# Masked multi-head attention with output projection, residual and layer normalisation

A Trainium2 kernel in raw Bass, and a series of changes to it. Each change is traced through the code, then its result is given.

The kernel processes 128 sequences in 32 groups of four, with a Python-unrolled `beginning()` and `ending()` on the compute and sync queues around a `step` that runs mostly inside `Fori`. The tensor engine forms the q, k and v projections, the scores, the context and the output product, using high and low float32r halves for the projections. The vector engine masks, finds maxima, turns 32 by 32 blocks and computes statistics; the scalar engine rounds, exponentiates and evacuates PSUM; gpsimd builds mask biases and normalises. The sync engine loads `x` whole, for the residual and the first matmul transposes, and as `x_blocks` for `turn_x`, and moves the probabilities through DRAM to finish their transpose. All ordering between engines and DMAs is by explicit counting semaphores, with the helper `past` waiting for item n to be finished and emitting no wait when its constant count is zero or less.

## The inputs

The reference program's inputs, by name, type and shape:

~~~text
x: float32 [128, 128, 384]
adj: bool [128, 128, 128]
L0_gnn_Wq: float32 [384, 384]
L0_gnn_bq: float32 [384]
L0_gnn_Wk: float32 [384, 384]
L0_gnn_bk: float32 [384]
L0_gnn_Wv: float32 [384, 384]
L0_gnn_bv: float32 [384]
L0_gnn_Wf: float32 [384, 384]
L0_gnn_bf: float32 [384]
~~~

## The kernel

This version passes the check below.

~~~python
from contextlib import ExitStack
import concourse.bass as bass
from concourse import mybir
ALU = mybir.AluOpType
ACT = mybir.ActivationFunctionType
AX = mybir.AxisListType
F32 = mybir.dt.float32
F32R = mybir.dt.float32r
U8 = mybir.dt.uint8
P = 128
BATCH = 128
SEQ = 128
HID = 384
HEADS = 6
HEAD = HID // HEADS
KC = HID // P
MATS = HEADS // 2
GROUP = 4
GTOK = GROUP * SEQ
GROUPS = BATCH // GROUP
LAST = GROUPS - 1
TURN = 2
BANK = 512
BLK = 32
BLOCKS = SEQ // BLK
MASKED = -9000000000000000.0
LOWEST = -3.0e38
SCALE = 1.0 / HEAD ** 0.5
EPS = 1e-5
RING = TURN * GROUP
BY_MATMUL = TURN * GROUP
BY_VECTOR = tuple(range(BATCH - 5, BATCH))
TURNED_HERE = (BATCH - 2, BATCH - 1)
TURNS = GROUPS // TURN - 1
QK_JOBS = [("q", 0), ("k", 0), ("q", 1), ("k", 1), ("k", 2), ("q", 2)]
CTX_BANKS = (0, 3, 1, 4)
NJ = len(QK_JOBS)
HALF = NJ // 2
WARM_UPS = (10, 4)
DMA = 16
def real(g, count=GROUPS):
    return not isinstance(g, int) or 0 <= g < count
def past(eng, sem, n, per=1):
    value = (n + 1) * per
    if isinstance(value, int) and value <= 0:
        return
    eng.wait_ge(sem, value)
def run_steps(eng, step, first=0, turns=TURNS):
    for g in range(first, TURN):
        step(g // TURN, g % TURN)
    with eng.Fori(1, turns) as i:
        for c in range(TURN):
            step(i, c)
    for g in range(turns * TURN, LAST):
        step(g // TURN, g % TURN)
def attention_block(nc, x, adj, wq, bq, wk, bk, wv, bv, wf, bf, out):
    ctx = ExitStack()
    with ctx:
        def sb(name, shape, dt=F32):
            return ctx.enter_context(nc.sbuf_tensor(name, shape, dt))
        def sem(name):
            return ctx.enter_context(nc.semaphore(name))
        x_in = sb("x_in", [P, RING, HID])
        x_bias = sb("x_bias", [P, RING, HID])
        x_blocks = sb("x_blocks", [P, TURN, KC, GROUP * BLOCKS, BLK])
        xT = sb("xT", [P, GROUP, KC, SEQ])
        xT_hi = sb("xT_hi", [P, TURN, KC, GTOK], F32R)
        xT_lo = sb("xT_lo", [P, TURN, KC, GTOK], F32R)
        w_hi = {m: sb(f"w{m}_hi", [P, KC, HID], F32R) for m in "qkvf"}
        w_lo = {m: sb(f"w{m}_lo", [P, KC, HID], F32R) for m in "qkvf"}
        qT = sb("qT", [P, TURN, MATS, GTOK])
        kT = sb("kT", [P, TURN, MATS, GTOK])
        v_sb = sb("v_sb", [P, RING, HID])
        adj_u8 = sb("adj_u8", [P, TURN, GROUP, SEQ], U8)
        mask_bias = sb("mask_bias", [P, GROUP, SEQ])
        probs = sb("probs", [P, GROUP, HEADS, SEQ])
        row_max = sb("row_max", [P, GROUP, HEADS])
        neg_max = sb("neg_max", [P, GROUP, HEADS])
        row_sum = sb("row_sum", [P, GROUP, HEADS])
        inv_sum = sb("inv_sum", [P, GROUP, HEADS])
        p_turned = sb("p_turned", [P, 2, BLOCKS, HEADS, BLK])
        pT = sb("pT", [P, GROUP, BLOCKS, HEADS, BLK])
        p_out = nc.dram_tensor("p_out", (RING, P, HEADS * SEQ), F32).ap()
        cT_hi = sb("cT_hi", [P, GROUP, KC, SEQ], F32R)
        cT_lo = sb("cT_lo", [P, GROUP, KC, SEQ], F32R)
        y_sb = sb("y_sb", [P, GROUP, HID])
        w_raw = {"q": y_sb[:, 0:KC, :]}
        for m, later in (("v", probs[:, 0:2, :, :].rearrange("p e h k -> p (e h k)")),
                         ("k", probs[:, 2:4, :, :].rearrange("p e h k -> p (e h k)")),
                         ("f", pT[:, :, :, :, :].rearrange("p n a h j -> p (n a h j)"))):
            w_raw[m] = later[:, 0:KC * HID].rearrange("p (c n) -> p c n", n=HID)
        stats = sb("stats", [P, GROUP, 6])
        mean_var = sb("mean_var", [P, 3 * GROUP, 2])
        var_eps = sb("var_eps", [P, 3 * GROUP, 1])
        rstd = sb("rstd", [P, 3 * GROUP, 1])
        minus_half = sb("minus_half", [P, 1])
        ident = sb("ident", [P, P])
        bq_col = sb("bq_col", [P, KC])
        bk_col = sb("bk_col", [P, KC])
        bv_col = sb("bv_col", [P, KC])
        ones = sb("ones", [P, P])
        bv_rows = sb("bv_rows", [P, KC, HID])
        bf_row = sb("bf_row", [P, HID])
        bias_row = sb("bias_row", [P, HID])
        def ps(name, banks):
            return ctx.enter_context(nc.psum_tensor(name, [P, banks * BANK], F32))
        scores_ps = ps("scores_ps", 6)
        work_ps = [ps("work_ps0", 1), ps("work_ps1", 1)]
        def apart(eng):
            eng.nop(nofuse=True)
        def score_cols(e, h):
            tile = e * MATS + h // 2
            first = (h % 2 * MATS + tile // 4) * BANK + tile % 4 * SEQ
            return slice(first, first + SEQ)
        def ctx_bank(e):
            bank = CTX_BANKS[e]
            return scores_ps[:, bank * BANK:(bank + 1) * BANK]
        bias_bank = scores_ps[:, 5 * BANK:5 * BANK + HID]
        def stats_slot(e, n):
            late = n // GROUP - LAST + 2 if isinstance(n, int) else 0
            return max(late, 0) * GROUP + e
        def y_slot(e, n):
            if isinstance(n, int) and n >= LAST * GROUP:
                return qT[:, 0, :, :].rearrange("p m t -> p (m t)")[:, e * HID:(e + 1) * HID]
            if isinstance(n, int) and n >= (LAST - 1) * GROUP:
                return xT[:, e, :, :].rearrange("p k s -> p (k s)")
            return y_sb[:, e, :]
        def turned_bank(e, half):
            return work_ps[half] if e == GROUP - 1 else scores_ps[:, (2 + half * MATS) * BANK:(3 + half * MATS) * BANK]
        def tokens(e):
            return slice(e * SEQ, (e + 1) * SEQ)
        def chunks(ap):
            return ap[:, 0:HID].rearrange("p (c s) -> p c s", c=KC)
        def by_matmul(n):
            return isinstance(n, int) and n < BY_MATMUL
        def xT_bank(e):
            return scores_ps[:, e * BANK:(e + 1) * BANK]
        def xT_source(e, n):
            return chunks(xT_bank(e)) if by_matmul(n) else xT[:, e, :, :]
        x_loaded = [sem(f"x_loaded{n}") for n in range(RING)]
        x_blocks_loaded = [sem(f"x_blocks_loaded{n}") for n in range(TURN)]
        adj_loaded = [sem(f"adj_loaded{n}") for n in range(TURN)]
        y_stored = [sem(f"y_stored{n}") for n in range(GROUP)]
        p_stored = [sem(f"p_stored{n}") for n in range(2)]
        pT_landed = [sem(f"pT_landed{n}") for n in range(GROUP)]
        wf_loaded = sem("wf_loaded")
        w_part_loaded = {m: [sem(f"w{m}_loaded{k}") for k in range(KC)] for m in "qkv"}
        qk_biases_loaded = sem("qk_biases_loaded")
        vf_biases_loaded = sem("vf_biases_loaded")
        half_ready = sem("half_ready")
        ident_ready = sem("ident_ready")
        w_split = {m: sem(f"w{m}_split") for m in "qkvf"}
        w_hi_ready = {m: sem(f"w{m}_hi_ready") for m in "qkvf"}
        ones_ready = sem("ones_ready")
        bv_scaled = sem("bv_scaled")
        bias_mm = sem("bias_mm")
        bias_row_ready = sem("bias_row_ready")
        scores_done = sem("scores_done")
        pT_done = sem("pT_done")
        pT_copied = sem("pT_copied")
        v_done = sem("v_done")
        out_done = sem("out_done")
        qk_done = sem("qk_done")
        ctx_done = sem("ctx_done")
        xT_done = sem("xT_done")
        cT_split = sem("cT_split")
        xT_split = sem("xT_split")
        x_turned = sem("x_turned")
        blocks_turned = sem("blocks_turned")
        max_found = sem("max_found")
        max_negated = sem("max_negated")
        sum_inverted = sem("sum_inverted")
        y_added = sem("y_added")
        y_stats = sem("y_stats")
        y_aggr = sem("y_aggr")
        var_ready = sem("var_ready")
        cT_hi_ready = sem("cT_hi_ready")
        xT_hi_ready = sem("xT_hi_ready")
        exp_done = sem("exp_done")
        v_copied = sem("v_copied")
        qk_copied = sem("qk_copied")
        masked_ready = sem("masked_ready")
        x_biased = sem("x_biased")
        probs_ready = sem("probs_ready")
        rstd_ready = sem("rstd_ready")
        y_ready = sem("y_ready")
        last_y_ready = sem("last_y_ready")
        def first_of(i, c):
            return (TURN * i + c) * GROUP
        def load_weight_rows(eng, m, w, k):
            eng.dma_start(w_raw[m][:, k, :], w[k * P:(k + 1) * P, :]).then_inc(w_part_loaded[m][k], DMA)
        def load_weight_part(eng, m, w, k):
            cols = slice(k * P, (k + 1) * P)
            eng.dma_start(w_raw[m][:, :, cols], w[:, cols].rearrange("(c p) n -> p c n", p=P)
                          ).then_inc(w_part_loaded[m][k], DMA)
        def part(m, k):
            return (slice(k, k + 1), slice(0, HID)) if m == "v" else (slice(0, KC), slice(k * P, (k + 1) * P))
        def load_bias_column(eng, dst, b, loaded):
            eng.dma_start(dst[:, :], b.rearrange("(c p) -> p c", p=P), allow_slow_non_contiguous=True
                          ).then_inc(loaded, DMA)
        block = ctx.enter_context(nc.Block())
        @block.sync
        def _(sp):
            def load_x(n, slot):
                past(sp, x_biased, n - RING)
                if isinstance(n, int):
                    past(sp, xT_done, min(n - RING, BY_MATMUL - 1))
                sp.dma_start(x_in[:, slot, :], x[bass.ds(n, 1), :, :].rearrange("b p d -> p (b d)")
                             ).then_inc(x_loaded[slot], DMA)
            def load_x_blocks(i, c, moves):
                g, slot = TURN * i + c, c % TURN
                if moves[0] == 0:
                    past(sp, x_turned, (g - 2) * GROUP + GROUP - 1 - BY_MATMUL)
                rows = x[bass.ds(g * GROUP, GROUP), :, :].rearrange("n (a j) d -> j (n a) d", j=BLK)
                for m in moves:
                    k, b = m // BLOCKS, m % BLOCKS
                    first = k * P + b * BLK
                    sp.dma_start(x_blocks[b * BLK:(b + 1) * BLK, slot, k, :, :],
                                 rows[:, :, first:first + BLK]).then_inc(x_blocks_loaded[slot], DMA)
            def load_adj(i, c):
                g, slot = TURN * i + c, c % TURN
                past(sp, masked_ready, (g - 2) * GROUP + GROUP - 1)
                sp.dma_start(adj_u8[:, slot, :, :],
                             adj[bass.ds(g * 2 * (GROUP // 2), GROUP), :, :].rearrange("b q k -> q b k")
                             ).then_inc(adj_loaded[slot], DMA)
            def store_blocks(c, e, n):
                past(sp, blocks_turned, n)
                sp.dma_start(p_out[c * GROUP + e], p_turned[:, e % 2, :, :, :].rearrange("p b h j -> p (b h j)")
                             ).then_inc(p_stored[e % 2], DMA)
            def load_blocks(i, c, e, n):
                past(sp, p_stored[e % 2], 2 * (TURN * i + c) + e // 2, per=DMA)
                past(sp, ctx_done, n - GROUP)
                for b in range(BLOCKS):
                    sp.dma_start(pT[b * BLK:(b + 1) * BLK, e, :, :, :].rearrange("i a h j -> i a (h j)"),
                                 p_out[c * GROUP + e].rearrange("(a i) (b f) -> b i a f", a=BLOCKS, b=BLOCKS)[b]
                                 ).then_inc(pT_landed[e], DMA)
            def store_y(e, n):
                if isinstance(n, int) and n in BY_VECTOR:
                    sp.wait_ge(last_y_ready, BY_VECTOR.index(n) + 1)
                else:
                    past(sp, y_ready, n)
                sp.dma_start(out[bass.ds(n, 1), :, :].rearrange("b p d -> p (b d)"), y_slot(e, n)
                             ).then_inc(y_stored[e], DMA)
            def step(i, c):
                g, n = TURN * i + c, first_of(i, c)
                if real(g + 3) and not by_matmul(n + 3 * GROUP):
                    load_x_blocks(i, c + 3, range(0, 4))
                if real(g - 2):
                    for e in (2, 3):
                        store_y(e, n - 2 * GROUP + e)
                if real(g + 2):
                    load_adj(i, c + 2)
                if real(g + 1) and not by_matmul(n + GROUP):
                    for e in range(GROUP):
                        load_x(n + GROUP + e, (c + 1) % TURN * GROUP + e)
                if real(g):
                    store_blocks(c, 0, n)
                if real(g + 3) and not by_matmul(n + 3 * GROUP):
                    load_x_blocks(i, c + 3, range(4, 8))
                if real(g):
                    load_blocks(i, c, 0, n)
                    store_blocks(c, 1, n + 1)
                if real(g + 3) and not by_matmul(n + 3 * GROUP):
                    load_x_blocks(i, c + 3, range(8, 12))
                if real(g):
                    load_blocks(i, c, 1, n + 1)
                    for e in (2, 3):
                        store_blocks(c, e, n + e)
                        load_blocks(i, c, e, n + e)
                if real(g - 1):
                    for e in (0, 1):
                        store_y(e, n - GROUP + e)
            def beginning():
                load_x(0, 0)
                load_weight_rows(sp, "v", wv, 1)
                for n in range(1, GROUP):
                    load_x(n, n)
                load_weight_part(sp, "k", wk, 0)
                load_bias_column(sp, bq_col, bq, qk_biases_loaded)
                load_bias_column(sp, bk_col, bk, qk_biases_loaded)
                load_weight_part(sp, "k", wk, 1)
                load_weight_part(sp, "q", wq, 2)
                for n in range(GROUP, BY_MATMUL):
                    load_x(n, n)
                load_bias_column(sp, bv_col, bv, vf_biases_loaded)
                sp.dma_start(bf_row[:, :], bf.rearrange("(a n) -> a n", a=1).broadcast_to([P, HID])
                             ).then_inc(vf_biases_loaded, DMA)
                sp.dma_start(w_raw["f"][:, :, :], wf.rearrange("(c p) n -> p c n", p=P)).then_inc(wf_loaded, DMA)
            def ending():
                n = LAST * GROUP
                store_y(2, n - 2 * GROUP + 2)
                for e in (0, 1):
                    store_blocks(LAST % TURN, e, n + e)
                    load_blocks(LAST // TURN, LAST % TURN, e, n + e)
                store_y(3, n - 2 * GROUP + 3)
                for e in range(GROUP):
                    store_y(e, n - GROUP + e)
                for e in range(GROUP):
                    store_y(e, n + e)
            beginning()
            run_steps(sp, step, -2, TURNS - 1)
            ending()
            for slot in range(GROUP):
                sp.wait_ge(y_stored[slot], DMA * GROUPS)
        @block.tensor
        def _(pe):
            def split_product(dst, pairs, done, n_chunks=KC):
                for k in range(n_chunks):
                    s_hi, s_lo, m_hi, m_lo = pairs(k)
                    nc.tensor.matmul(dst, s_hi, m_hi, start=k == 0, stop=False)
                    nc.tensor.matmul(dst, s_hi, m_lo, start=False, stop=False)
                    last = nc.tensor.matmul(dst, s_lo, m_hi, start=False, stop=k == n_chunks - 1)
                last.then_inc(done, 1)
            def scores(i, c):
                g, n = TURN * i + c, first_of(i, c)
                past(pe, qk_copied, g, per=NJ)
                past(pe, y_added, n - GROUP - 1)
                if isinstance(g, int) and g == 0:
                    pe.wait_ge(xT_split, BY_MATMUL)
                for e in range(GROUP):
                    if isinstance(g, int) and g == 0 and e == 2:
                        pe.wait_ge(bias_row_ready, 1)
                    for h in range(HEADS):
                        rows = slice(h % 2 * HEAD, (h % 2 + 1) * HEAD)
                        last = nc.tensor.matmul(scores_ps[:, score_cols(e, h)], qT[rows, c, h // 2, tokens(e)],
                                                kT[rows, c, h // 2, tokens(e)], start=True, stop=True)
                    last.then_inc(scores_done, 1)
            def ctx_product(i, c, e):
                g, n = TURN * i + c, first_of(i, c) + e
                past(pe, v_copied, n)
                if isinstance(n, int) and n in TURNED_HERE:
                    pe.wait_ge(pT_copied, 2 * (TURNED_HERE.index(n) + 1))
                else:
                    past(pe, pT_landed[e], g, per=BLOCKS * DMA)
                if isinstance(g, int) and g == LAST:
                    past(pe, y_added, n - GROUP)
                else:
                    past(pe, max_found, first_of(i, c) + GROUP + max(e, 1) - (e == 3))
                dst = ctx_bank(e)
                for h in range(HEADS):
                    half = h % 2 * HEAD
                    last = nc.tensor.matmul(dst[half:half + HEAD, h // 2 * SEQ:(h // 2 + 1) * SEQ],
                                            v_sb[:, c % TURN * GROUP + e, h * HEAD:(h + 1) * HEAD],
                                            pT[:, e, :, h, :], start=True, stop=True)
                last.then_inc(ctx_done, 1)
            def out_product(e, n):
                if isinstance(n, int) and n == 0:
                    pe.wait_ge(w_split["f"], KC)
                pe.wait_ge(cT_split, n + 1)
                split_product(ctx_bank(e)[:, 0:HID], lambda k: (
                    cT_hi[:, e, k, :], cT_lo[:, e, k, :], w_hi["f"][:, k, :], w_lo["f"][:, k, :]), out_done)
            def qk_product(i, c, j):
                mat, m = QK_JOBS[j]
                g, n = TURN * i + c, first_of(i, c)
                if isinstance(g, int) and g == 0:
                    pe.wait_ge(w_split[mat], m + 1)
                past(pe, xT_split, n + GROUP - 1)
                if j < 2:
                    past(pe, v_copied, max(n - GROUP, 0) + 2 + j if isinstance(n, int) else n - GROUP + 2 + j)
                else:
                    past(pe, qk_copied, g * NJ + j - 2)
                split_product(work_ps[j % 2][:, :], lambda k: (
                    w_hi[mat][:, k, m * P:(m + 1) * P], w_lo[mat][:, k, m * P:(m + 1) * P],
                    xT_hi[:, c % TURN, k, :], xT_lo[:, c % TURN, k, :]), qk_done)
            def v_operands(c, e):
                return lambda k: (xT_hi[:, c % TURN, k, tokens(e)], xT_lo[:, c % TURN, k, tokens(e)],
                                  w_hi["v"][:, k, :], w_lo["v"][:, k, :])
            def v_product(i, c, e):
                g, n = TURN * i + c, first_of(i, c) + e
                past(pe, xT_split, n)
                if e >= 2:
                    past(pe, v_copied, n - 2)
                elif not isinstance(g, int) or g > 0:
                    past(pe, qk_copied, g * NJ + NJ - 2 + e)
                split_product(work_ps[e % 2][:, 0:HID], v_operands(c, e), v_done)
            def first_v():
                pe.wait_ge(xT_split, 1)
                dst = work_ps[0][:, 0:HID]
                for k in range(KC):
                    x_hi, x_lo, v_hi, v_lo = v_operands(0, 0)(k)
                    pe.wait_ge(w_split["v"], k + 1)
                    nc.tensor.matmul(dst, x_hi, v_hi, start=k == 0, stop=False)
                    nc.tensor.matmul(dst, x_hi, v_lo, start=False, stop=False)
                    last = nc.tensor.matmul(dst, x_lo, v_hi, start=False, stop=k == KC - 1)
                last.then_inc(v_done, 1)
            def transpose_x(n):
                pe.wait_ge(x_loaded[n], DMA)
                past(pe, xT_split, n - GROUP)
                for k in range(KC):
                    last = nc.tensor.transpose(xT_bank(n % GROUP)[:, k * SEQ:(k + 1) * SEQ],
                                               x_in[:, n, k * P:(k + 1) * P], ident[:, :])
                last.then_inc(xT_done, 1)
            def transpose_p(e, n):
                pe.wait_ge(probs_ready, n + 1)
                if e == GROUP - 1:
                    pe.wait_ge(v_copied, n + 1)
                for h in range(HEADS):
                    last = nc.tensor.transpose(turned_bank(e, h // MATS)[:, h % MATS * SEQ:(h % MATS + 1) * SEQ],
                                               probs[:, e, h, :], ident[:, :])
                last.then_inc(pT_done, 1)
            def warm_up(n):
                for _ in range(n):
                    nc.tensor.transpose(work_ps[1][:, 0:P], ident[:, :], ident[:, :])
            def bias_product():
                pe.wait_ge(bv_scaled, KC)
                pe.wait_ge(ones_ready, 1)
                nc.tensor.matmul(bias_bank, ones[:, :], bv_rows[:, KC - 1, :], start=True, stop=True
                                 ).then_inc(bias_mm, 1)
            def step(i, c):
                g, n = TURN * i + c, first_of(i, c)
                scores(i, c)
                for j in range(HALF):
                    qk_product(i, c + 1, j)
                if real(g - 1):
                    for e in range(GROUP):
                        ctx_product(i, c - 1, e)
                for j in range(HALF, NJ):
                    qk_product(i, c + 1, j)
                if real(g - 1):
                    for e in range(GROUP):
                        out_product(e, n - GROUP + e)
                if real(g + 1, LAST):
                    for e in range(GROUP):
                        v_product(i, c + 1, e)
            def ending():
                i, c, n = LAST // TURN, LAST % TURN, LAST * GROUP
                v_product(i, c, 0)
                scores(i, c)
                v_product(i, c, 1)
                for e in (0, 1):
                    ctx_product(i, c - 1, e)
                v_product(i, c, 2)
                for e in (2, 3):
                    ctx_product(i, c - 1, e)
                v_product(i, c, 3)
                for e in range(3):
                    out_product(e, n - GROUP + e)
                transpose_p(2, n + 2)
                out_product(3, n - GROUP + 3)
                transpose_p(3, n + 3)
                for e in range(GROUP):
                    ctx_product(i, c, e)
                for e in range(GROUP):
                    out_product(e, n + e)
            def beginning():
                pe.wait_ge(ident_ready, 2)
                warm_up(WARM_UPS[0])
                transpose_x(0)
                warm_up(WARM_UPS[1])
                transpose_x(1)
                first_v()
                transpose_x(2)
                v_product(0, 0, 1)
                transpose_x(3)
                v_product(0, 0, 2)
                v_product(0, 0, 3)
                for j in range(NJ):
                    qk_product(0, 0, j)
                    if j in (1, 3):
                        transpose_x(GROUP + j - 1)
                        transpose_x(GROUP + j)
                bias_product()
            beginning()
            run_steps(pe, step)
            ending()
        @block.vector
        def _(dve):
            def split_weight(m, k):
                chunk, cols = part(m, k)
                dve.wait_ge(w_hi_ready[m], k + 1)
                nc.vector.tensor_tensor(w_lo[m][:, chunk, cols], w_raw[m][:, chunk, cols],
                                        w_hi[m][:, chunk, cols].bitcast(F32), ALU.subtract).then_inc(w_split[m], 1)
            def round_last_ctx(e):
                n = (LAST - 1) * GROUP + e
                dve.wait_ge(ctx_done, n + 1)
                past(dve, out_done, n - GROUP)
                nc.vector.tensor_copy(cT_hi[:, e, :, :], chunks(ctx_bank(e))).then_inc(cT_hi_ready, 1)
            def split_ctx(e, n):
                dve.wait_ge(cT_hi_ready, n + 1)
                nc.vector.tensor_tensor(cT_lo[:, e, :, :], chunks(ctx_bank(e)), cT_hi[:, e, :, :].bitcast(F32),
                                        ALU.subtract).then_inc(cT_split, 1)
            def turn_x(i, c, e):
                g, n, slot = TURN * i + c, first_of(i, c) + e, c % TURN
                past(dve, x_blocks_loaded[slot], i + c // TURN - 1, per=KC * BLOCKS * DMA)
                past(dve, xT_split, n - GROUP)
                nc.vector.transpose(xT[:, e, :, :].rearrange("p k (a j) -> p k a j", a=BLOCKS),
                                    x_blocks[:, slot, :, e * BLOCKS:(e + 1) * BLOCKS, :]).then_inc(x_turned, 1)
            def split_x(c, e, n):
                par, tok = c % TURN, tokens(e)
                past(dve, xT_hi_ready, n)
                nc.vector.tensor_tensor(xT_lo[:, par, :, tok], xT_source(e, n),
                                        xT_hi[:, par, :, tok].bitcast(F32), ALU.subtract).then_inc(xT_split, 1)
            def mask_and_max(e, n):
                past(dve, scores_done, n if e == GROUP - 1 else n + 1)
                past(dve, masked_ready, n)
                past(dve, blocks_turned, n - GROUP)
                apart(dve)
                for h in range(HEADS):
                    last = nc.vector.tensor_tensor_reduce(
                        out=probs[:, e, h, :], in0=scores_ps[:, score_cols(e, h)], in1=mask_bias[:, e, :],
                        scale=SCALE, scalar=LOWEST, op0=ALU.add, op1=ALU.max,
                        accum_out=row_max[:, e, h:h + 1])
                last.then_inc(max_found, 1)
                past(dve, max_found, n)
                nc.vector.tensor_scalar(neg_max[:, e, :], row_max[:, e, :], -1.0, None, ALU.mult
                                        ).then_inc(max_negated, 1)
            def turn_blocks(i, c, e, n):
                past(dve, probs_ready, n)
                past(dve, p_stored[e % 2], 2 * (TURN * i + c) + e // 2 - 1, per=DMA)
                nc.vector.transpose(p_turned[:, e % 2, :, :, :].rearrange("p b h j -> p h b j"),
                                    probs[:, e, :, :].rearrange("p h (b k) -> p h b k", b=BLOCKS)
                                    ).then_inc(blocks_turned, 1)
            def invert_sums(e, n):
                past(dve, exp_done, n)
                past(dve, probs_ready, n - GROUP)
                nc.vector.reciprocal(inv_sum[:, e, :], row_sum[:, e, :]).then_inc(sum_inverted, 1)
            def add_residual(i, c, e, n):
                past(dve, out_done, n)
                past(dve, x_biased, n)
                if not isinstance(n, int) or n < (LAST - 1) * GROUP:
                    past(dve, y_stored[e], TURN * i + c - 1, per=DMA)
                nc.vector.tensor_tensor(y_slot(e, n), ctx_bank(e)[:, 0:HID],
                                        x_bias[:, c % TURN * GROUP + e, :], ALU.add).then_inc(y_added, 1)
            def find_stats(e, n):
                at = stats_slot(e, n)
                past(dve, y_added, n)
                nc.vector.bn_stats(stats[:, e, :], y_slot(e, n)).then_inc(y_stats, 1)
                past(dve, y_stats, n)
                if at < GROUP:
                    past(dve, y_ready, n - GROUP)
                apart(dve)
                nc.vector.bn_aggr(mean_var[:, at, :], stats[:, e, :]).then_inc(y_aggr, 1)
                past(dve, y_aggr, n)
                nc.vector.tensor_scalar(var_eps[:, at, :], mean_var[:, at, 1:2], EPS, None, ALU.add
                                        ).then_inc(var_ready, 1)
            def normalise_last(e, n):
                at = stats_slot(e, n)
                dve.wait_ge(rstd_ready, n + 1)
                nc.vector.tensor_scalar(y_slot(e, n), y_slot(e, n), mean_var[:, at, 0:1], rstd[:, at, 0:1],
                                        ALU.subtract, ALU.mult).then_inc(last_y_ready, 1)
            def step(i, c):
                g, n = TURN * i + c, first_of(i, c)
                for e in range(3):
                    mask_and_max(e, n + e)
                invert_sums(0, n)
                mask_and_max(3, n + 3)
                if real(g + 2):
                    for e in (0, 1):
                        turn_x(i, c + 2, e)
                invert_sums(1, n + 1)
                if real(g + 2):
                    for e in (2, 3):
                        turn_x(i, c + 2, e)
                turn_blocks(i, c, 0, n)
                if real(g - 1):
                    for e in (0, 1):
                        split_ctx(e, n - GROUP + e)
                turn_blocks(i, c, 1, n + 1)
                invert_sums(2, n + 2)
                if real(g - 1):
                    for e in (2, 3):
                        split_ctx(e, n - GROUP + e)
                turn_blocks(i, c, 2, n + 2)
                if real(g - 1):
                    for e in (0, 1):
                        add_residual(i, c - 1, e, n - GROUP + e)
                    find_stats(0, n - GROUP)
                invert_sums(3, n + 3)
                if real(g - 1):
                    find_stats(1, n - GROUP + 1)
                    for e in (2, 3):
                        add_residual(i, c - 1, e, n - GROUP + e)
                turn_blocks(i, c, 3, n + 3)
                if real(g + 2):
                    for e in range(GROUP):
                        split_x(c, e, n + 2 * GROUP + e)
                if real(g - 1):
                    for e in (2, 3):
                        find_stats(e, n - GROUP + e)
            def ending():
                i, c, n = LAST // TURN, LAST % TURN, LAST * GROUP
                for e in range(3):
                    mask_and_max(e, n + e)
                invert_sums(0, n)
                split_ctx(0, n - GROUP)
                mask_and_max(3, n + 3)
                turn_blocks(i, c, 0, n)
                split_ctx(1, n - GROUP + 1)
                invert_sums(1, n + 1)
                round_last_ctx(2)
                split_ctx(2, n - GROUP + 2)
                invert_sums(2, n + 2)
                round_last_ctx(3)
                split_ctx(3, n - GROUP + 3)
                turn_blocks(i, c, 1, n + 1)
                add_residual(i, c - 1, 0, n - GROUP)
                add_residual(i, c - 1, 1, n - GROUP + 1)
                invert_sums(3, n + 3)
                find_stats(0, n - GROUP)
                add_residual(i, c - 1, 2, n - GROUP + 2)
                find_stats(1, n - GROUP + 1)
                add_residual(i, c - 1, 3, n - GROUP + 3)
                find_stats(2, n - GROUP + 2)
                split_ctx(0, n)
                find_stats(3, n - GROUP + 3)
                for e in range(1, GROUP):
                    split_ctx(e, n + e)
                for e in range(GROUP):
                    add_residual(i, c, e, n + e)
                    find_stats(e, n + e)
                    if e > 1:
                        normalise_last(3, n - GROUP + 3) if e == 2 else normalise_last(0, n)
                for e in range(1, GROUP):
                    normalise_last(e, n + e)
            def beginning():
                split_weight("v", 0)
                split_x(0, 0, 0)
                split_weight("v", 1)
                split_weight("v", 2)
                for e in range(1, GROUP):
                    split_x(0, e, e)
                split_weight("q", 0)
                split_weight("k", 0)
                split_weight("q", 1)
                for k in range(1, KC):
                    split_weight("k", k)
                split_weight("q", 2)
                for e in (0, 1):
                    split_x(1, e, GROUP + e)
                dve.wait_ge(wf_loaded, DMA)
                dve.wait_ge(vf_biases_loaded, 2 * DMA)
                nc.vector.tensor_scalar(bv_rows[:, 0, :], w_raw["f"][:, 0, :], bv_col[:, 0:1], None, ALU.mult
                                        ).then_inc(bv_scaled, 1)
                for k in range(1, KC):
                    dve.wait_ge(bv_scaled, k)
                    nc.vector.scalar_tensor_tensor(bv_rows[:, k, :], w_raw["f"][:, k, :], bv_col[:, k:k + 1],
                                                   bv_rows[:, k - 1, :], ALU.mult, ALU.add).then_inc(bv_scaled, 1)
                for e in (2, 3):
                    split_x(1, e, GROUP + e)
                for k in range(KC):
                    split_weight("f", k)
                dve.wait_ge(bias_mm, 1)
                nc.vector.tensor_tensor(bias_row[:, :], bias_bank, bf_row[:, :], ALU.add
                                        ).then_inc(bias_row_ready, 1)
            beginning()
            run_steps(dve, step)
            ending()
        @block.scalar
        def _(act):
            load_weight_rows(act, "v", wv, 0)
            load_weight_rows(act, "v", wv, 2)
            def round_weight(m, k):
                act.wait_ge(w_part_loaded[m][k], DMA)
                cols = slice(k * P, (k + 1) * P)
                nc.scalar.copy(w_hi[m][:, :, cols], w_raw[m][:, :, cols]).then_inc(w_hi_ready[m], 1)
            def round_x(c, e, n):
                if by_matmul(n):
                    act.wait_ge(xT_done, n + 1)
                else:
                    past(act, x_turned, n - BY_MATMUL)
                    past(act, v_done, n - RING)
                nc.scalar.copy(xT_hi[:, c % TURN, :, tokens(e)], xT_source(e, n)).then_inc(xT_hi_ready, 1)
            def round_ctx(e, n):
                past(act, ctx_done, n)
                past(act, out_done, n - GROUP)
                nc.scalar.copy(cT_hi[:, e, :, :], chunks(ctx_bank(e))).then_inc(cT_hi_ready, 1)
            def exps(e, n, first=0, end=HEADS):
                if first == 0:
                    act.wait_ge(max_negated, n + 1)
                for h in range(first, end):
                    last = nc.scalar.activation(probs[:, e, h, :], probs[:, e, h, :], ACT.Exp,
                                                bias=neg_max[:, e, h:h + 1], scale=1.0,
                                                accum_out=row_sum[:, e, h:h + 1])
                if end == HEADS:
                    last.then_inc(exp_done, 1)
            def copy_v(c, e, n):
                past(act, v_done, n)
                past(act, ctx_done, n - RING)
                nc.scalar.copy(v_sb[:, c % TURN * GROUP + e, :], work_ps[e % 2][:, 0:HID]).then_inc(v_copied, 1)
            def copy_qk(i, c, j):
                mat, m = QK_JOBS[j]
                g = TURN * i + c
                past(act, qk_done, g * NJ + j)
                past(act, scores_done, (g - 2) * GROUP + GROUP - 1)
                dst, col = (qT, bq_col) if mat == "q" else (kT, bk_col)
                nc.scalar.activation(dst[:, c % TURN, m, :], work_ps[j % 2][:, :], ACT.Identity,
                                     bias=col[:, m:m + 1], scale=1.0).then_inc(qk_copied, 1)
            def step(i, c):
                g, n = TURN * i + c, first_of(i, c)
                exps(0, n, end=2)
                copy_qk(i, c + 1, 0)
                exps(0, n, first=2)
                copy_qk(i, c + 1, 1)
                exps(1, n + 1)
                copy_qk(i, c + 1, 2)
                if real(g - 1):
                    for e in (0, 1):
                        round_ctx(e, n - GROUP + e)
                exps(2, n + 2, end=2)
                copy_qk(i, c + 1, 3)
                exps(2, n + 2, first=2)
                copy_qk(i, c + 1, 4)
                if real(g - 1):
                    for e in (2, 3):
                        round_ctx(e, n - GROUP + e)
                exps(3, n + 3)
                copy_qk(i, c + 1, 5)
                if real(g + 2):
                    for e in range(GROUP):
                        round_x(c, e, n + 2 * GROUP + e)
                if real(g + 1, LAST):
                    for e in range(GROUP):
                        copy_v(c + 1, e, n + GROUP + e)
            def copy_pT(e, n):
                act.wait_ge(pT_done, TURNED_HERE.index(n) + 1)
                past(act, ctx_done, n - GROUP)
                for half in range(2):
                    nc.scalar.copy(pT[:, e, :, half * MATS:(half + 1) * MATS, :].rearrange("p a h j -> p h a j"),
                                   turned_bank(e, half)[:, 0:HID].rearrange("p (h a j) -> p h a j", h=MATS, a=BLOCKS)
                                   ).then_inc(pT_copied, 1)
            def ending():
                c, n = LAST % TURN, LAST * GROUP
                copy_v(c, 0, n)
                exps(0, n)
                copy_v(c, 1, n + 1)
                round_ctx(0, n - GROUP)
                exps(1, n + 1)
                round_ctx(1, n - GROUP + 1)
                exps(2, n + 2)
                copy_v(c, 2, n + 2)
                exps(3, n + 3)
                copy_v(c, 3, n + 3)
                for e in (2, 3):
                    copy_pT(e, n + e)
                for e in range(GROUP):
                    round_ctx(e, n + e)
            def beginning():
                round_x(0, 0, 0)
                load_weight_part(act, "q", wq, 0)
                load_weight_part(act, "q", wq, 1)
                load_weight_part(act, "k", wk, 2)
                round_x(0, 1, 1)
                round_x(0, 2, 2)
                copy_v(0, 0, 0)
                round_x(0, 3, 3)
                copy_v(0, 1, 1)
                round_weight("q", 0)
                round_weight("k", 0)
                round_weight("q", 1)
                round_weight("k", 1)
                copy_v(0, 2, 2)
                round_weight("k", 2)
                copy_v(0, 3, 3)
                round_weight("q", 2)
                act.wait_ge(qk_biases_loaded, 2 * DMA)
                for half in range(2):
                    copy_qk(0, 0, 2 * half)
                    copy_qk(0, 0, 2 * half + 1)
                    for e in (2 * half, 2 * half + 1):
                        round_x(1, e, GROUP + e)
                copy_qk(0, 0, 4)
                copy_qk(0, 0, 5)
            beginning()
            run_steps(act, step)
            ending()
        @block.gpsimd
        def _(pool):
            nc.gpsimd.memset(minus_half[:, :], -0.5).then_inc(half_ready, 1)
            nc.gpsimd.memset(ident[:, :], 0.0).then_inc(ident_ready, 1)
            pool.wait_ge(ident_ready, 1)
            nc.gpsimd.affine_select(out=ident[:, :], in_=ident[:, :], compare_op=ALU.not_equal, fill=1.0,
                                    base=0, pattern=[[-1, P]], channel_multiplier=1).then_inc(ident_ready, 1)
            nc.gpsimd.memset(ones[:, :], 1.0).then_inc(ones_ready, 1)
            for m in "vf":
                for k in range(KC):
                    chunk, cols = part(m, k)
                    if m == "v":
                        pool.wait_ge(w_part_loaded["v"][k], DMA)
                    else:
                        pool.wait_ge(wf_loaded, DMA)
                    nc.gpsimd.tensor_copy(w_hi[m][:, chunk, cols], w_raw[m][:, chunk, cols]
                                          ).then_inc(w_hi_ready[m], 1)
            pool.wait_ge(half_ready, 1)
            def make_mask_bias(i, c, e):
                g, n, par = TURN * i + c, first_of(i, c) + e, c % TURN
                past(pool, adj_loaded[par], i + c // TURN, per=DMA)
                past(pool, max_found, n - GROUP)
                apart(pool)
                nc.gpsimd.tensor_scalar(mask_bias[:, e, :], adj_u8[:, par, e, :], -MASKED / SCALE,
                                        MASKED / SCALE, ALU.mult, ALU.add).then_inc(masked_ready, 1)
            def add_bias(i, c, e, n):
                slot = c * GROUP + e
                past(pool, x_loaded[slot], i, per=DMA)
                past(pool, y_added, n - RING)
                nc.gpsimd.tensor_tensor(x_bias[:, slot, :], x_in[:, slot, :], bias_row[:, :], ALU.add
                                        ).then_inc(x_biased, 1)
            def normalise_y(e, n):
                at = stats_slot(e, n)
                pool.wait_ge(var_ready, n + 1)
                nc.gpsimd.tensor_tensor(rstd[:, at, :], var_eps[:, at, :], minus_half[:, :], ALU.pow
                                        ).then_inc(rstd_ready, 1)
                if isinstance(n, int) and n in BY_VECTOR:
                    return
                pool.wait_ge(rstd_ready, n + 1)
                apart(pool)
                nc.gpsimd.tensor_scalar(y_slot(e, n), y_slot(e, n), mean_var[:, at, 0:1], rstd[:, at, 0:1],
                                        ALU.subtract, ALU.mult).then_inc(y_ready, 1)
            def normalise_probs(e, n):
                pool.wait_ge(sum_inverted, n + 1)
                nc.gpsimd.tensor_tensor(probs[:, e, :, :], probs[:, e, :, :],
                                        inv_sum[:, e, :].unsqueeze(2).broadcast_to([P, HEADS, SEQ]), ALU.mult
                                        ).then_inc(probs_ready, 1)
            def step(i, c):
                g, n = TURN * i + c, first_of(i, c)
                if real(g - 2):
                    for e in (2, 3):
                        normalise_y(e, n - 2 * GROUP + e)
                for e in range(3):
                    add_bias(i, c, e, n + e)
                normalise_probs(0, n)
                for e in (0, 1):
                    make_mask_bias(i, c + 1, e)
                add_bias(i, c, 3, n + 3)
                normalise_probs(1, n + 1)
                for e in (2, 3):
                    make_mask_bias(i, c + 1, e)
                for e in (2, 3):
                    normalise_probs(e, n + e)
                if real(g - 1):
                    for e in (0, 1):
                        normalise_y(e, n - GROUP + e)
            def beginning():
                for e in range(GROUP):
                    make_mask_bias(0, 0, e)
                pool.wait_ge(bias_row_ready, 1)
            def ending():
                i, c, n = LAST // TURN, LAST % TURN, LAST * GROUP
                normalise_y(2, n - 2 * GROUP + 2)
                normalise_probs(0, n)
                for e in (0, 1):
                    add_bias(i, c, e, n + e)
                for e in range(1, GROUP):
                    normalise_probs(e, n + e)
                for e in (2, 3):
                    add_bias(i, c, e, n + e)
                normalise_y(3, n - 2 * GROUP + 3)
                for e in range(GROUP):
                    normalise_y(e, n - GROUP + e)
                for e in range(GROUP):
                    normalise_y(e, n + e)
            beginning()
            run_steps(pool, step)
            ending()
_INS = ["x", "adj", "L0_gnn_Wq", "L0_gnn_bq", "L0_gnn_Wk", "L0_gnn_bk", "L0_gnn_Wv", "L0_gnn_bv",
        "L0_gnn_Wf", "L0_gnn_bf"]
def kernel(**inputs):
    import numpy as _np
    import concourse.bacc as _bacc
    from concourse import mybir as _mybir
    from concourse.bass_utils import run_bass_kernel_spmd as _run
    nc = _bacc.Bacc("TRN2", target_bir_lowering=False, num_devices=1)
    arrays, args = {}, []
    for name in _INS:
        a = _np.ascontiguousarray(inputs[name])
        arrays[f"in_{name}"] = a
        args.append(nc.dram_tensor(f"in_{name}", a.shape, _mybir.dt.from_np(a.dtype), kind="ExternalInput").ap())
    out = nc.dram_tensor("out_0", (BATCH, SEQ, HID), F32, kind="ExternalOutput").ap()
    attention_block(nc, *args, out)
    r = _run(nc, [arrays], core_ids=[0])
    return r.results[0]["out_0"]
~~~

## The check

Each version is built for the chip and then run in the instruction-level simulator with its race detector on. The run must end, and the outputs must be finite and agree with the reference within bounds. A version can fail by a data race (a PSUM bank conflict among them), a semaphore race, a deadlock, NaN or inf, wrong values, a read of memory that it has not written, or a refusal by the build. The simulator fills memory that was never written with NaN and refuses most reads of bytes that still belong to an earlier tile.

## Change 1, to the kernel above

~~~diff
--- before.py
+++ after.py
@@ -747,19 +747,16 @@
                 round_weight("q", 0)
                 round_weight("k", 0)
                 round_weight("q", 1)
+                copy_v(0, 2, 2)
                 round_weight("k", 1)
-                copy_v(0, 2, 2)
                 round_weight("k", 2)
                 copy_v(0, 3, 3)
                 round_weight("q", 2)
                 act.wait_ge(qk_biases_loaded, 2 * DMA)
-                for half in range(2):
-                    copy_qk(0, 0, 2 * half)
-                    copy_qk(0, 0, 2 * half + 1)
-                    for e in (2 * half, 2 * half + 1):
-                        round_x(1, e, GROUP + e)
-                copy_qk(0, 0, 4)
-                copy_qk(0, 0, 5)
+                for j in range(NJ):
+                    copy_qk(0, 0, j)
+                    if j < GROUP:
+                        round_x(1, j, GROUP + j)
             beginning()
             run_steps(act, step)
             ending()
~~~

The scalar engine's `beginning()` runs `copy_v(0, 2, 2)` ahead of `round_weight("k", 1)` and alternates single `copy_qk` and `round_x` calls. Two things are to be checked: whether each `round_x(1, j, GROUP + j)` waits on an `xT_done` count that needs no later `copy_qk`, and whether `v_done` reaches three without the "k" weight chunk rounded after the moved `copy_v`.

The tensor engine's `beginning()` issues jobs 0 and 1, transposes 4 and 5, jobs 2 and 3, then transposes 6 and 7. `round_x(1, 0, 4)` and `round_x(1, 1, 5)` await `xT_done` at 5 and 6. Jobs 0 and 1 ahead of those transposes have j < 2 and wait on `v_copied` at 3 and 4, not on `qk_copied`. The next two await 7 and 8; job 3 ahead of them needs `qk_copied` at 2, and jobs 0 and 1 are copied before `round_x(1, 2, 6)`. Each awaited transpose therefore needs only earlier copies. The n and j sequences still rise, so the counts keep their meaning.

`v_done` reaches 3 at `v_product(0, 0, 2)`, which awaits `xT_split` at 3 and `v_copied` at 1. `round_x(0, 2, 2)` and `copy_v(0, 0, 0)` precede the moved copy. On the vector engine `split_x(0, 2, 2)` precedes every "k" split, and gpsimd rounds the "v" weights. Chunk 1 of "k" is first needed by job 3, which awaits `w_split["k"]` at 2.

Verdict: it passes the check.

Result: the version passed the check.

## Change 2, on top of change 1

~~~diff
--- before.py
+++ after.py
@@ -28,8 +28,8 @@
 SCALE = 1.0 / HEAD ** 0.5
 EPS = 1e-5
 RING = TURN * GROUP
-BY_MATMUL = TURN * GROUP
-BY_VECTOR = tuple(range(BATCH - 5, BATCH))
+BY_MATMUL = GROUP
+BY_SCALAR = tuple(range(BATCH - 8, BATCH - 1))
 TURNED_HERE = (BATCH - 2, BATCH - 1)
 TURNS = GROUPS // TURN - 1
 QK_JOBS = [("q", 0), ("k", 0), ("q", 1), ("k", 1), ("k", 2), ("q", 2)]
@@ -93,6 +93,7 @@
         mean_var = sb("mean_var", [P, 3 * GROUP, 2])
         var_eps = sb("var_eps", [P, 3 * GROUP, 1])
         rstd = sb("rstd", [P, 3 * GROUP, 1])
+        scaled_mean = sb("scaled_mean", [P, 3 * GROUP, 1])
         minus_half = sb("minus_half", [P, 1])
         ident = sb("ident", [P, P])
         bq_col = sb("bq_col", [P, KC])
@@ -184,6 +185,8 @@
         probs_ready = sem("probs_ready")
         rstd_ready = sem("rstd_ready")
         y_ready = sem("y_ready")
+        mean_scaled = sem("mean_scaled")
+        scalar_y_ready = sem("scalar_y_ready")
         last_y_ready = sem("last_y_ready")
         def first_of(i, c):
             return (TURN * i + c) * GROUP
@@ -235,8 +238,10 @@
                                  p_out[c * GROUP + e].rearrange("(a i) (b f) -> b i a f", a=BLOCKS, b=BLOCKS)[b]
                                  ).then_inc(pT_landed[e], DMA)
             def store_y(e, n):
-                if isinstance(n, int) and n in BY_VECTOR:
-                    sp.wait_ge(last_y_ready, BY_VECTOR.index(n) + 1)
+                if isinstance(n, int) and n in BY_SCALAR:
+                    sp.wait_ge(scalar_y_ready, BY_SCALAR.index(n) + 1)
+                elif isinstance(n, int) and n == BATCH - 1:
+                    sp.wait_ge(last_y_ready, 1)
                 else:
                     past(sp, y_ready, n)
                 sp.dma_start(out[bass.ds(n, 1), :, :].rearrange("b p d -> p (b d)"), y_slot(e, n)
@@ -280,12 +285,13 @@
                 load_bias_column(sp, bk_col, bk, qk_biases_loaded)
                 load_weight_part(sp, "k", wk, 1)
                 load_weight_part(sp, "q", wq, 2)
-                for n in range(GROUP, BY_MATMUL):
-                    load_x(n, n)
+                load_x_blocks(0, 1, range(KC * BLOCKS))
                 load_bias_column(sp, bv_col, bv, vf_biases_loaded)
                 sp.dma_start(bf_row[:, :], bf.rearrange("(a n) -> a n", a=1).broadcast_to([P, HID])
                              ).then_inc(vf_biases_loaded, DMA)
                 sp.dma_start(w_raw["f"][:, :, :], wf.rearrange("(c p) n -> p c n", p=P)).then_inc(wf_loaded, DMA)
+                for n in range(GROUP, RING):
+                    load_x(n, n)
             def ending():
                 n = LAST * GROUP
                 store_y(2, n - 2 * GROUP + 2)
@@ -426,11 +432,9 @@
                 i, c, n = LAST // TURN, LAST % TURN, LAST * GROUP
                 v_product(i, c, 0)
                 scores(i, c)
-                v_product(i, c, 1)
-                for e in (0, 1):
-                    ctx_product(i, c - 1, e)
-                v_product(i, c, 2)
-                for e in (2, 3):
+                for e in (1, 2):
+                    v_product(i, c, e)
+                for e in range(GROUP):
                     ctx_product(i, c - 1, e)
                 v_product(i, c, 3)
                 for e in range(3):
@@ -456,9 +460,6 @@
                 v_product(0, 0, 3)
                 for j in range(NJ):
                     qk_product(0, 0, j)
-                    if j in (1, 3):
-                        transpose_x(GROUP + j - 1)
-                        transpose_x(GROUP + j)
                 bias_product()
             beginning()
             run_steps(pe, step)
@@ -481,7 +482,7 @@
                                         ALU.subtract).then_inc(cT_split, 1)
             def turn_x(i, c, e):
                 g, n, slot = TURN * i + c, first_of(i, c) + e, c % TURN
-                past(dve, x_blocks_loaded[slot], i + c // TURN - 1, per=KC * BLOCKS * DMA)
+                past(dve, x_blocks_loaded[slot], i + c // TURN - 1 + c % TURN, per=KC * BLOCKS * DMA)
                 past(dve, xT_split, n - GROUP)
                 nc.vector.transpose(xT[:, e, :, :].rearrange("p k (a j) -> p k a j", a=BLOCKS),
                                     x_blocks[:, slot, :, e * BLOCKS:(e + 1) * BLOCKS, :]).then_inc(x_turned, 1)
@@ -625,6 +626,8 @@
                 for k in range(1, KC):
                     split_weight("k", k)
                 split_weight("q", 2)
+                for e in range(GROUP):
+                    turn_x(0, 1, e)
                 for e in (0, 1):
                     split_x(1, e, GROUP + e)
                 dve.wait_ge(wf_loaded, DMA)
@@ -796,10 +799,14 @@
                 pool.wait_ge(var_ready, n + 1)
                 nc.gpsimd.tensor_tensor(rstd[:, at, :], var_eps[:, at, :], minus_half[:, :], ALU.pow
                                         ).then_inc(rstd_ready, 1)
-                if isinstance(n, int) and n in BY_VECTOR:
+                if isinstance(n, int) and n == BATCH - 1:
                     return
                 pool.wait_ge(rstd_ready, n + 1)
                 apart(pool)
+                if isinstance(n, int) and n in BY_SCALAR:
+                    nc.gpsimd.tensor_tensor(scaled_mean[:, at, :], mean_var[:, at, 0:1], rstd[:, at, :], ALU.mult
+                                            ).then_inc(mean_scaled, 1)
+                    return
                 nc.gpsimd.tensor_scalar(y_slot(e, n), y_slot(e, n), mean_var[:, at, 0:1], rstd[:, at, 0:1],
                                         ALU.subtract, ALU.mult).then_inc(y_ready, 1)
             def normalise_probs(e, n):
~~~

The second group of `x` moves from matmul transposes to `x_blocks` and `turn_x`, and late outputs are gated on `scalar_y_ready`. Two things are to be checked: whether some instruction raises `scalar_y_ready` to every count `store_y` awaits, and whether the loads in sync's `beginning()` and `step` together fill each `x_blocks` and `x_in` slot once per count awaited on `x_blocks_loaded` and `x_loaded`.

`store_y` awaits `scalar_y_ready` at 1 to 7 for n = 120 to 126, and no instruction increments that semaphore. Sync would stop for good at `store_y` for n = 120. That store lies in its `ending()`, so this fault is met only if the run gets that far.

Sync's `beginning()` issues `load_x_blocks(0, 1, range(KC * BLOCKS))`, 12 DMAs filling slot 1 with group 1. With `BY_MATMUL` 4, `by_matmul(4)` is false, so step g = -2 calls `load_x_blocks(i, c + 3, range(0, 4))` with i = -1 and c = 0: group 1 and slot 1 again. Its `x_turned` index is -4 + 3 - 4 = -5, so no wait is emitted, and the loads between wait for nothing either. The Trainium skill's page "DMA: Bandwidth & Descriptors" states that one queue does not order two writes. The two writes of `x_blocks` race.

Both copy the same rows, but 24 DMAs bring `x_blocks_loaded[1]` to 384, the count `turn_x` awaits for group 3. Slots 4 to 7 of `x_in` are likewise loaded twice, in `beginning()` and step 0, putting `x_loaded` one load ahead.

Verdict: it fails with a data race.

Result: the version failed with a data race.

~~~text
RaceCondition: Single-core race (core 0)
WRITE(x_blocks) without proper synchronization with prior op WRITE(x_blocks) that updates x_blocks_loaded1 to 16, but this WRITE only waited on x_blocks_loaded1 >= 0. Both are SDMA packets (numbered per (queue, engine) ring, over the whole run, in the order their producers registered them): prior is packets on HWDGE queue of SP (qSPDynamicHW) engines 0,1,2,3,4,5,6,7,8,9,10,11,12,13,14,15 (#10 on engine 0); current is packets on HWDGE queue of SP (qSPDynamicHW) engines 0,1,2,3,4,5,6,7,8,9,10,11,12,13,14,15 (#29 on engine 0): same ring (engine 0), but no packet from #10 up to (not including) #29 [cut]
[cut]
~~~

## Change 3, on top of change 1

~~~diff
--- before.py
+++ after.py
@@ -28,8 +28,8 @@
 SCALE = 1.0 / HEAD ** 0.5
 EPS = 1e-5
 RING = TURN * GROUP
-BY_MATMUL = TURN * GROUP
-BY_VECTOR = tuple(range(BATCH - 5, BATCH))
+BY_MATMUL = GROUP
+BY_SCALAR = tuple(range(BATCH - 8, BATCH - 1))
 TURNED_HERE = (BATCH - 2, BATCH - 1)
 TURNS = GROUPS // TURN - 1
 QK_JOBS = [("q", 0), ("k", 0), ("q", 1), ("k", 1), ("k", 2), ("q", 2)]
@@ -93,6 +93,7 @@
         mean_var = sb("mean_var", [P, 3 * GROUP, 2])
         var_eps = sb("var_eps", [P, 3 * GROUP, 1])
         rstd = sb("rstd", [P, 3 * GROUP, 1])
+        scaled_mean = sb("scaled_mean", [P, 3 * GROUP, 1])
         minus_half = sb("minus_half", [P, 1])
         ident = sb("ident", [P, P])
         bq_col = sb("bq_col", [P, KC])
@@ -184,6 +185,8 @@
         probs_ready = sem("probs_ready")
         rstd_ready = sem("rstd_ready")
         y_ready = sem("y_ready")
+        mean_scaled = sem("mean_scaled")
+        scalar_y_ready = sem("scalar_y_ready")
         last_y_ready = sem("last_y_ready")
         def first_of(i, c):
             return (TURN * i + c) * GROUP
@@ -235,8 +238,10 @@
                                  p_out[c * GROUP + e].rearrange("(a i) (b f) -> b i a f", a=BLOCKS, b=BLOCKS)[b]
                                  ).then_inc(pT_landed[e], DMA)
             def store_y(e, n):
-                if isinstance(n, int) and n in BY_VECTOR:
-                    sp.wait_ge(last_y_ready, BY_VECTOR.index(n) + 1)
+                if isinstance(n, int) and n in BY_SCALAR:
+                    sp.wait_ge(scalar_y_ready, BY_SCALAR.index(n) + 1)
+                elif isinstance(n, int) and n == BATCH - 1:
+                    sp.wait_ge(last_y_ready, 1)
                 else:
                     past(sp, y_ready, n)
                 sp.dma_start(out[bass.ds(n, 1), :, :].rearrange("b p d -> p (b d)"), y_slot(e, n)
@@ -280,8 +285,6 @@
                 load_bias_column(sp, bk_col, bk, qk_biases_loaded)
                 load_weight_part(sp, "k", wk, 1)
                 load_weight_part(sp, "q", wq, 2)
-                for n in range(GROUP, BY_MATMUL):
-                    load_x(n, n)
                 load_bias_column(sp, bv_col, bv, vf_biases_loaded)
                 sp.dma_start(bf_row[:, :], bf.rearrange("(a n) -> a n", a=1).broadcast_to([P, HID])
                              ).then_inc(vf_biases_loaded, DMA)
@@ -426,11 +429,9 @@
                 i, c, n = LAST // TURN, LAST % TURN, LAST * GROUP
                 v_product(i, c, 0)
                 scores(i, c)
-                v_product(i, c, 1)
-                for e in (0, 1):
-                    ctx_product(i, c - 1, e)
-                v_product(i, c, 2)
-                for e in (2, 3):
+                for e in (1, 2):
+                    v_product(i, c, e)
+                for e in range(GROUP):
                     ctx_product(i, c - 1, e)
                 v_product(i, c, 3)
                 for e in range(3):
@@ -456,9 +457,6 @@
                 v_product(0, 0, 3)
                 for j in range(NJ):
                     qk_product(0, 0, j)
-                    if j in (1, 3):
-                        transpose_x(GROUP + j - 1)
-                        transpose_x(GROUP + j)
                 bias_product()
             beginning()
             run_steps(pe, step)
@@ -625,8 +623,6 @@
                 for k in range(1, KC):
                     split_weight("k", k)
                 split_weight("q", 2)
-                for e in (0, 1):
-                    split_x(1, e, GROUP + e)
                 dve.wait_ge(wf_loaded, DMA)
                 dve.wait_ge(vf_biases_loaded, 2 * DMA)
                 nc.vector.tensor_scalar(bv_rows[:, 0, :], w_raw["f"][:, 0, :], bv_col[:, 0:1], None, ALU.mult
@@ -635,10 +631,12 @@
                     dve.wait_ge(bv_scaled, k)
                     nc.vector.scalar_tensor_tensor(bv_rows[:, k, :], w_raw["f"][:, k, :], bv_col[:, k:k + 1],
                                                    bv_rows[:, k - 1, :], ALU.mult, ALU.add).then_inc(bv_scaled, 1)
-                for e in (2, 3):
-                    split_x(1, e, GROUP + e)
                 for k in range(KC):
                     split_weight("f", k)
+                for e in range(GROUP):
+                    turn_x(0, 1, e)
+                for e in range(GROUP):
+                    split_x(1, e, GROUP + e)
                 dve.wait_ge(bias_mm, 1)
                 nc.vector.tensor_tensor(bias_row[:, :], bias_bank, bf_row[:, :], ALU.add
                                         ).then_inc(bias_row_ready, 1)
@@ -711,6 +709,11 @@
                 if real(g + 1, LAST):
                     for e in range(GROUP):
                         copy_v(c + 1, e, n + GROUP + e)
+            def normalise_late(e, n):
+                at = stats_slot(e, n)
+                act.wait_ge(mean_scaled, BY_SCALAR.index(n) + 1)
+                nc.scalar.activation(y_slot(e, n), y_slot(e, n), ACT.Identity, bias=scaled_mean[:, at, :],
+                                     scale=rstd[:, at, :]).then_inc(scalar_y_ready, 1)
             def copy_pT(e, n):
                 act.wait_ge(pT_done, TURNED_HERE.index(n) + 1)
                 past(act, ctx_done, n - GROUP)
@@ -734,6 +737,8 @@
                     copy_pT(e, n + e)
                 for e in range(GROUP):
                     round_ctx(e, n + e)
+                for m in BY_SCALAR:
+                    normalise_late(m % GROUP, m)
             def beginning():
                 round_x(0, 0, 0)
                 load_weight_part(act, "q", wq, 0)
@@ -796,10 +801,14 @@
                 pool.wait_ge(var_ready, n + 1)
                 nc.gpsimd.tensor_tensor(rstd[:, at, :], var_eps[:, at, :], minus_half[:, :], ALU.pow
                                         ).then_inc(rstd_ready, 1)
-                if isinstance(n, int) and n in BY_VECTOR:
+                if isinstance(n, int) and n == BATCH - 1:
                     return
                 pool.wait_ge(rstd_ready, n + 1)
                 apart(pool)
+                if isinstance(n, int) and n in BY_SCALAR:
+                    nc.gpsimd.tensor_scalar(scaled_mean[:, at, :], mean_var[:, at, 0:1], rstd[:, at, 0:1], -1.0,
+                                            ALU.mult, ALU.mult).then_inc(mean_scaled, 1)
+                    return
                 nc.gpsimd.tensor_scalar(y_slot(e, n), y_slot(e, n), mean_var[:, at, 0:1], rstd[:, at, 0:1],
                                         ALU.subtract, ALU.mult).then_inc(y_ready, 1)
             def normalise_probs(e, n):
~~~

The second group of `x` moves to `x_blocks` and `turn_x`, and the scalar engine normalises the `BY_SCALAR` outputs in `normalise_late`. Two things are to be checked: whether the `x_blocks_loaded[1]` count awaited in `turn_x` covers the load that each call reads, and whether each late `y_slot` is normalised exactly once, with `normalise_last` still called in the vector engine's `ending()`.

`turn_x(0, 1, e)` computes the index `i + c // TURN - 1` as 0 + 0 - 1 = -1, so `past` emits no wait on `x_blocks_loaded[1]`. The only wait left is `xT_split` at e + 1. The writer is sync: with `BY_MATMUL` 4, `by_matmul(4)` is false, and step g = -2 loads group 1 into slot 1. The vector engine's earlier wait on `wf_loaded` names a DMA issued before those loads, and its other earlier waits concern weights, biases and the first group. Nothing orders the read of `x_blocks` after its write, so the first added transpose races with the load. The same formula makes group 3 await 192, which group 1's 12 DMAs already supply.

`normalise_late` runs on the scalar engine for n = 120 to 126. The vector engine's `ending()` still calls `normalise_last` for 123 to 127, so 123 to 126 are normalised by both engines with no wait between them. The store of 127 awaits `last_y_ready` at 1, which 123 raises. This second fault lies in the endings; the unordered read comes in `beginning()`.

Verdict: it fails with a data race.

Result: the version failed with a data race.

~~~text
RaceCondition: Single-core race (core 0)
READ(x_blocks) without proper synchronization with prior op WRITE(x_blocks) that updates x_blocks_loaded1 to 16, but this READ only waited on x_blocks_loaded1 >= 0. The prior op is SDMA packets on HWDGE queue of SP (qSPDynamicHW) engines 0,1,2,3,4,5,6,7,8,9,10,11,12,13,14,15 (#13 on engine 0).
Prior Instruction I-65 :  SP DMACopy out=[dt.float32@x_blocks_set+1536:[[3072, 32], [32, 16], [1, 32]]] in=[dt.float32@in_x_set+196608:[[384, 32], [12288, 16], [1, 32]]] queue=qSPDynamicHW mode=Copy oob_is_err=True cce_op=AluOpType.bypass single_packet=False ant_dge_precooked=True  update:S[x_blocks_loaded1]+=16
[cut]
~~~
